# A change to a kernel

A Trainium2 kernel in raw Bass. Each change is traced through the code before it is run; then its result is given, and at the end why.

## The inputs

From the reference program:

~~~python
kernel_name = 'mk_seq_preln_d1_jaxref_r2_d8caa2'
_drawn_inputs = setup_inputs
def setup_inputs(seed: int=0):
    np.random.seed(seed)
    _w = jnp.asarray
    def _L0_attn_setup():
        import jax, jax.numpy as jnp
        import numpy as np
        EMBED_DIM = 512
        NUM_HEADS = 16
        HEAD_DIM = EMBED_DIM // NUM_HEADS
        FEATURE_EPS = 1e-06
        DEN_EPS = 1e-06
        key = jax.random.key(seed)
        k_x, k_qw, k_qb, k_ow, k_ob = jax.random.split(key, 5)
        b, l = (2, 1024)
        x = jax.random.normal(k_x, (b, l, EMBED_DIM), dtype=jnp.float32)
        s = 1.0 / np.sqrt(EMBED_DIM)
        qkv_w = jax.random.uniform(k_qw, (3 * EMBED_DIM, EMBED_DIM), minval=-s, maxval=s, dtype=jnp.float32)
        qkv_b = jax.random.uniform(k_qb, (3 * EMBED_DIM,), minval=-s, maxval=s, dtype=jnp.float32)
        out_w = jax.random.uniform(k_ow, (EMBED_DIM, EMBED_DIM), minval=-s, maxval=s, dtype=jnp.float32)
        out_b = jax.random.uniform(k_ob, (EMBED_DIM,), minval=-s, maxval=s, dtype=jnp.float32)
        return {'x': x, 'qkv_w': qkv_w, 'qkv_b': qkv_b, 'out_w': out_w, 'out_b': out_b}
    _L0_attn_in = _L0_attn_setup()
    def _L0_ffn_setup():
        import jax, jax.numpy as jnp
        import numpy as np
        EPS = 1e-05
        key = jax.random.key(seed)
        kx, kw, kb = jax.random.split(key, 3)
        B, S, K, N = (8, 4096, 512, 512)
        x = jax.random.normal(kx, (B, S, K), dtype=jnp.float32)
        W = jax.random.normal(kw, (N, K), dtype=jnp.float32) * 0.02
        weight_scale = jnp.maximum(jnp.max(jnp.abs(W), axis=1, keepdims=True) / 127.0, EPS)
        weight_int8 = jnp.clip(jnp.round(W / weight_scale), -128, 127).astype(jnp.int8)
        bias = jax.random.normal(kb, (N,), dtype=jnp.float32) * 0.01
        return {'x': x, 'weight_int8': weight_int8, 'weight_scale': weight_scale, 'bias': bias}
    _L0_ffn_in = _L0_ffn_setup()
    _d = {'L0_attn_x': _L0_attn_in['x'], 'L0_attn_qkv_w': _L0_attn_in['qkv_w'], 'L0_attn_qkv_b': _L0_attn_in['qkv_b'], 'L0_attn_out_w': _L0_attn_in['out_w'], 'L0_attn_out_b': _L0_attn_in['out_b'], 'L0_ffn_weight_int8': _L0_ffn_in['weight_int8'], 'L0_ffn_weight_scale': _L0_ffn_in['weight_scale'], 'L0_ffn_bias': _L0_ffn_in['bias']}
    _x0 = _d['L0_attn_x']
    _d['L0_attn_x'] = jax.random.normal(jax.random.fold_in(jax.random.key(seed), 1), (8, 1024, 512), dtype=_x0.dtype)
    del _x0
    return _d
def setup_inputs(seed=0):
    import zlib
    import numpy as np
    out = dict(_drawn_inputs(seed))
    spreads = {}
    factors = {'L0_attn_qkv_b': 3.677, 'L0_ffn_bias': 6.282}
    for name, (base, spread) in spreads.items():
        noise = np.random.default_rng([zlib.crc32(name.encode()), seed]).standard_normal(out[name].shape)
        drawn = base * np.exp(spread * noise) if base else spread * noise
        out[name] = jnp.asarray(drawn.astype(out[name].dtype))
    for name, factor in factors.items():
        out[name] = (out[name] * factor).astype(out[name].dtype)
    return out
~~~

## The kernel

This version passes the check below. Parts that the changes do not touch are left out, as marked.

~~~python
from contextlib import ExitStack
import numpy as np
import concourse.bass as bass
from concourse import mybir
ALU = mybir.AluOpType
ACT = mybir.ActivationFunctionType
AX = mybir.AxisListType
F32 = mybir.dt.float32
F32R = mybir.dt.float32r
BF16 = mybir.dt.bfloat16
F16 = mybir.dt.float16
I8 = mybir.dt.int8
I32 = mybir.dt.int32
P = 128
LN_EPS = 1e-05
FEATURE_EPS = 1e-06
DEN_EPS = 1e-06
SCALE_EPS = 1e-05
INT8_MAX = 127.0
SMALLEST = 1e-30
SCALE_FLOOR = 1e-20
EXPONENT_BITS = 0x7F800000
ROUND_MAGIC = 12582912.0
def build(nc, x, qkv_wt, qkv_b, qk_b, out_wt, out_b, ffn_wt, ffn_scale, ffn_bias, out):
    B, L, E = x.shape
    HEADS = 16
    D = E // HEADS
    EC = E // P
    CHUNK = P
    CB = L // CHUNK
    GROUP = 2
    GT = GROUP * CHUNK
    N = B * CB
    HG = HEADS // 4
    QK = 2 * HG
    VW = D + 1
    HB = HEADS // 2
    AHEAD = 2 * GROUP
    STACK_DMAS = 3 * 4
    LN_STEPS = 5
    WEIGHT_STEPS = 5
    FEATURE_STEPS = 10
    POWER_STEPS = 14
    OUT_STEPS = 6
    X_TOP = 2.0 ** 4
    W_TOP = 2.0 ** 10
    QK_TOP = X_TOP * W_TOP
    V_TOP = X_TOP * W_TOP
    OUT_TOP = 2.0 ** 10
    SCORE_TOP = 2.0 ** 13
    SCORE_FACTOR = SCORE_TOP / (D * QK_TOP ** 2)
    x_t = x.rearrange("b (c p) e -> (b c) p e", p=P)
    out_t = out.rearrange("b (c p) e -> (b c) p e", p=P)
    x1_spill = nc.dram_tensor("x1_spill", (N, P, E), F32, kind="Internal").ap()
    def tile_of(dram, n):
        return dram[n] if isinstance(n, int) else dram[bass.ds(n, 1)].rearrange("a p e -> (a p) e")
    with ExitStack() as top:
        def sem(name):
            return top.enter_context(nc.semaphore(name))
        def buf(stack, name, shape, dt=F32):
            return stack.enter_context(nc.sbuf_tensor(name, shape, dt))
# ... lines 62 to 68 left out
        RING = 2 * CB
# ... lines 70 to 78 left out
        wo_hi_done = sem("wo_hi_done")
        wo_lo_done = sem("wo_lo_done")
        wo_squared = sem("wo_squared")
        wo_sums_ready = sem("wo_sums_ready")
        wo_sums_read = sem("wo_sums_read")
        wo_bound_ready = sem("wo_bound_ready")
        out_step = sem("out_step")
# ... lines 86 to 118 left out
        kn_ready = sem("kn_ready")
# ... lines 120 to 134 left out
        def upto(b, c, per=1, k=None):
            return (b * CB + c) * per + (per if k is None else k)
        def upto_inner(b, c, per=1, k=None):
            return (b * (CB - 1) + c) * per + (per if k is None else k)
        def batches(eng, body):
            body(0, True, False)
            with eng.Fori(1, B - 1) as b:
                body(b, False, False)
            body(B - 1, False, True)
        with ExitStack() as one:
# ... lines 145 to 209 left out
            def bank(name, shape):
                return one.enter_context(nc.psum_tensor(name, shape, F32))
# ... lines 212 to 216 left out
            UNITS = [[("xt", 0)] + [("qk", i) for i in range(2, QK)],
# ... lines 218 to 221 left out
            def projections_of(c, last):
                units = [(c // GROUP + (2 if u in UNITS[1] and u[0] == "qk" else 1), u) for u in UNITS[c % GROUP][1:]]
                return [(g, u) for g, u in units if not (last and g >= CB // GROUP)]
# ... lines 225 to 230 left out
            def _(sp):
                def load_x(c):
                    sp.dma_start(xs[:, c, :], x_t[c]).then_inc(x_loaded[c], 16)
# ... lines 234 to 237 left out
                for c in range(GROUP, AHEAD):
                    load_x(c)
                sp.dma_start(wo_stage, out_wt.rearrange("(c p) n -> p c n", p=P)).then_inc(wo_loaded, 16)
                for c in range(AHEAD, CB):
                    load_x(c)
                def store_x1(b, c):
                    sp.wait_ge(x1_ready, upto(b, c))
                    sp.dma_start(tile_of(x1_spill, b * CB + c), xs[:, c % CB, :]).then_inc(x1_stored[c % CB], 16)
                def stack_parts(b, g, kq):
                    units = slice(kq * HG, (kq + 1) * HG)
                    for s, part in (((0, qk_hi), (1, qk_hi), (2, qk_lo)), ((0, qk_hi), (2, qk_hi), (1, qk_lo)))[kq]:
                        sp.wait_ge(qk_hi_done if part is qk_hi else qk_lo_done,
                                   upto(b, GROUP * g, QK // GROUP, (kq + 1) * HG))
                        for r in range(4):
                            sp.dma_start(stack[s * D:(s + 1) * D, g % 2, kq, r * HG:(r + 1) * HG, :],
                                         part[r * D:(r + 1) * D, units, :]).then_inc(stacked[kq], 16)
# ... lines 254 to 258 left out
                def body(b, first, last):
                    for c in range(CB):
                        if first and c == 1:
                            sp.wait_ge(wo_lo_done, 1)
                        if not (last and c // GROUP + 1 >= CB // GROUP):
                            stack_parts(b, c // GROUP + 1, c % GROUP)
                        move_x(b, c, first, last)
                        if last and c == CB - 2:
                            sp.wait_ge(v_ready, N)
                            for t in range(RING):
                                sp.dma_start(x1[t], x1_spill[t]).then_inc(x1_loaded[t], 16)
                def move_x(b, c, first, last):
                    if first and c == 0:
                        return
                    if last and c > 0:
                        return
                    store_x1(b, c - 1)
                    p = (c - 1) % CB
                    sp.wait_ge(x1_stored[p], (b if c == 0 else b + 1) * 16)
                    sp.wait_ge(x1_read, upto(b, c - 1))
                    sp.dma_start(xs[:, p, :], tile_of(x_t, b * CB + (c - 1 + CB))).then_inc(x_loaded[p], 16)
# ... lines 280 to 283 left out
            def _(pool):
# ... lines 285 to 291 left out
                def add_bias(b, c):
                    pool.wait_ge(xn_ready, upto(b, c))
                    pool.tensor_tensor(xs[:, c % CB, :], xs[:, c % CB, :], o_bias[:, :], ALU.add).then_inc(xb_ready, 1)
# ... lines 295 to 299 left out
                def add_eps(b, g):
                    for i in range(HG):
                        pool.wait_ge(qk_done, upto(b, GROUP * g, QK // GROUP, HG + i + 1))
                        pool.nop(nofuse=True)
                        pool.tensor_scalar(q_t[:, g % 2, i, :], q_t[:, g % 2, i, :], eps_scaled[:, 0:1], None, ALU.add
                                           ).then_inc(q_eps_done, 1)
                def split_values(b, c):
                    at = (slice(None), (c // GROUP) % 2, c % GROUP)
                    pool.wait_ge(v_hi_done, upto(b, c))
                    pool.tensor_tensor(v_lo[at], v1[at], v_hi[at], ALU.subtract).then_inc(v_lo_done, 1)
                add_eps(0, 0)
                for c in range(GROUP, AHEAD):
# ... lines 312 to 314 left out
                def body(b, first, last):
                    for c in range(CB):
                        for r in range(4):
                            pool.wait_ge(sc_low, upto(b, c, 4, r + 1))
                            pool.nop(nofuse=True)
                            for am in (am_hi, am_lo):
                                ins = pool.affine_select(out=am[:, r, :, :], in_=am[:, r, :, :], compare_op=ALU.is_ge,
                                                         fill=0.0, base=0, pattern=[[0, HG], [1, CHUNK]],
                                                         channel_multiplier=-1)
                            ins.then_inc(masked, 1)
                        if not (last and c >= CB - AHEAD):
                            add_bias(b, c + AHEAD)
                        g = c // GROUP + 1
                        if not (last and g >= CB // GROUP):
                            if c % GROUP == 0:
                                add_eps(b, g)
                            else:
                                for j in range(GROUP):
                                    split_values(b, GROUP * g + j)
                batches(pool, body)
            @block.tensor
            def _(pe):
                last_user = [None, None]
                def take_bank(b, kind, c, i):
                    n = unit_bank[(kind, c % GROUP if kind == "xt" else i)]
                    if last_user[n]:
                        was, wc, wi = last_user[n]
                        if was == "xt":
                            pe.wait_ge(xt_lo_done, upto(b, wc))
                        elif was == "qk":
                            pe.wait_ge(qk_done, upto(b, wc, QK // GROUP, wi + 1))
                        else:
                            pe.wait_ge(v_done, upto(b, wc))
                    last_user[n] = (kind, c, i)
                    return unit[:, n, :]
                def transpose_x(b, c):
                    dst = take_bank(b, "xt", c, 0)
                    pe.wait_ge(xn_ready, upto(b, c))
                    for i in range(EC):
                        mm = pe.transpose(dst[:, i * P:(i + 1) * P], xn[:, c % GROUP, i * P:(i + 1) * P], ident[:, :])
                    mm.then_inc(xt_ready, 1)
                def project_qk(b, g, i, dst=None):
                    f = ((i + HG) % QK) * P
                    if dst is None:
                        dst = take_bank(b, "qk", GROUP * g, i)
                    if i == 0:
                        pe.wait_ge(xt_lo_done, upto(b, GROUP * g + 1))
                    terms = [(k, wp, xp) for k in range(EC) for wp, xp in ((w_hi, xt_hi), (w_hi, xt_lo), (w_lo, xt_hi))]
                    for n, (k, wp, xp) in enumerate(terms):
                        mm = pe.matmul(dst[:, 0:GT], wp[:, k, f:f + P], xp[:, g % 2, k, :],
                                       start=(n == 0), stop=(n == len(terms) - 1))
                    mm.then_inc(qk_ready, 1)
                def project_v(b, g, j):
                    dst = take_bank(b, "v", GROUP * g + j, j)
                    terms = [(k, wp, xp) for k in range(EC) for wp, xp in ((w_hi, xt_hi), (w_lo, xt_hi), (w_hi, xt_lo))]
                    for n, (k, wp, xp) in enumerate(terms):
                        mm = pe.matmul(dst, xp[:, g % 2, k, j * P:(j + 1) * P], wp[:, k, 2 * E:3 * E],
                                       start=(n == 0), stop=(n == len(terms) - 1))
                    mm.then_inc(v_ready, 1)
                def project(b, g, u):
                    (project_qk if u[0] == "qk" else project_v)(b, g, u[1])
                def place(c):
                    return (c // GROUP) % 2, slice(c % GROUP * P, (c % GROUP + 1) * P)
# ... lines 378 to 388 left out
                                       start=True, stop=True)
                    mm.then_inc(sc_ready, 1)
                def transpose_attn(b, c):
                    pe.wait_ge(attn_ready, upto(b, c))
                    if c % CB < CB - 1:
                        pe.wait_ge(kn_copied, upto_inner(b, c))
                    for i in range(EC):
                        mm = pe.transpose(misc[:, i * P:(i + 1) * P],
                                          attn[:, 4 * i:4 * i + 4, :].rearrange("p h d -> p (h d)"), ident[:, :])
                    mm.then_inc(at_ready, 1)
                def project_out(b, c):
                    pe.wait_ge(at_lo_done, upto(b, c))
                    terms = [(k, wp, xp) for k in range(EC) for wp, xp in ((wo_hi, at_hi), (wo_lo, at_hi), (wo_hi, at_lo))]
                    for n, (k, wp, xp) in enumerate(terms):
                        mm = pe.matmul(misc[:, :], xp[:, k, :], wp[:, k, :], start=(n == 0), stop=(n == len(terms) - 1))
                    mm.then_inc(op_ready, 1)
                def transpose_keys(b, c, first):
                    par, at = place(c)
                    if not (first and c == 0):
                        pe.wait_ge(x1_ready, upto(b, c - 1))
                    for g in range(HG):
                        mm = pe.transpose(misc[:, g * P:(g + 1) * P], k_t[:, par, g, at], ident[:, :])
                    mm.then_inc(kn_ready, 1)
                def outputs(b, c, half, first):
                    par, at = place(c)
                    if not (first and c == 0):
                        pe.wait_ge(attn_ready, upto(b, c - 1))
                    if half == 0:
                        pe.wait_ge(v_lo_done, upto(b, c))
                        pe.wait_ge(masked, upto(b, c, 4))
                    clear = True
                    if c > 0:
                        pe.wait_ge(s_updated, upto_inner(b, c - 1, 2, half + 1))
                        for i in range(2):
                            g = 2 * half + i
                            pe.matmul(o[:, half, i * 4 * VW:(i + 1) * 4 * VW], q_t[:, par, g, at],
                                      state[:, g, :, :].rearrange("p h w -> p (h w)"),
# ... lines 426 to 435 left out
                def keys_values(b, c, half, first):
                    par, _at = place(c)
                    if half == 0:
                        pe.wait_ge(kn_copied, upto_inner(b, c))
                    if not (first and c == 0 and half == 0):
                        pe.wait_ge(s_updated, upto_inner(b, c, 2, half))
                    for i in range(2):
                        g = 2 * half + i
                        mm = pe.matmul(st[:, i * 4 * VW:(i + 1) * 4 * VW], kn[:, g, :],
                                       v1[:, par, c % GROUP, 4 * g:4 * g + 4, :].rearrange("p h w -> p (h w)"),
                                       start=True, stop=True)
                    mm.then_inc(st_ready, 1)
# ... lines 448 to 474 left out
                for k in range(EC):
                    mm = pe.matmul(misc[:, :], ones_bf[:, :], wo_squares[:, k, :], start=(k == 0), stop=(k == EC - 1))
                mm.then_inc(wo_sums_ready, 1)
                for i in range(2):
                    project(0, 1, ("qk", i))
                def body(b, first, last):
                    if not first:
                        for i in range(2):
                            last_user[unit_bank[("qk", i)]] = ("qk", GROUP, i)
                    for c in range(CB):
                        todo = projections_of(c, last)
                        def projections(n):
                            for g, u in todo[:n]:
                                project(b, g, u)
                            del todo[:n]
                        if not (last and c >= CB - AHEAD):
                            transpose_x(b, c + AHEAD)
                        scores(b, c, 0, first)
                        scores(b, c, 1, first)
                        if not (first and c == 0):
                            transpose_attn(b, c - 1)
                        projections(2 if c % GROUP == 0 else 1)
                        scores(b, c, 2, first)
                        scores(b, c, 3, first)
                        if c % GROUP == 1:
                            projections(1)
                        if first and c == 1:
                            pe.wait_ge(wo_lo_done, 1)
                        if not (first and c == 0):
                            project_out(b, c - 1)
                        projections(1)
                        if c < CB - 1:
                            transpose_keys(b, c, first)
                        outputs(b, c, 0, first)
                        if c % GROUP == 0:
                            projections(1)
                        outputs(b, c, 1, first)
                        if c < CB - 1:
                            keys_values(b, c, 0, first)
                        projections(len(todo))
                        if c < CB - 1:
                            keys_values(b, c, 1, first)
# ... lines 517 to 520 left out
            def _(act):
# ... lines 522 to 527 left out
                def ln_root(b, g):
                    act.wait_ge(ln_var, b * (CB // GROUP) + g + 1)
                    act.activation(sq[:, :], ve[:, :], ACT.Sqrt).then_inc(ln_sqrt, 1)
                def split_x(b, c):
                    act.wait_ge(xt_ready, upto(b, c))
                    act.activation(xt_hi[:, (c // GROUP) % 2, :, c % GROUP * P:(c % GROUP + 1) * P],
                                   unit[:, unit_bank[("xt", c % GROUP)], :].rearrange("p (c n) -> p c n", c=EC),
                                   ACT.Copy).then_inc(xt_hi_done, 1)
                def features(b, g, i, src=None):
                    f = (i + HG) % QK
                    act.wait_ge(qk_ready, upto(b, GROUP * g, QK // GROUP, i + 1))
                    if src is None:
                        src = unit[:, unit_bank[("qk", i)], :]
                    act.activation((k_t if i < HG else q_t)[:, g % 2, i % HG, :], src[:, 0:GT], ACT.Relu,
                                   bias=qk_bias_scaled[:, f:f + 1]).then_inc(qk_done, 1)
                def split_qk(b, g, units):
                    for i in units:
                        if i < HG:
                            act.wait_ge(qk_done, upto(b, GROUP * g, QK // GROUP, i + 1))
                            act.activation(qk_hi[:, i, :], k_t[:, g % 2, i, :], ACT.Identity, bias=eps_scaled[:, 1:2]
                                           ).then_inc(qk_hi_done, 1)
                        else:
                            act.wait_ge(q_eps_done, upto(b, GROUP * g, HG // GROUP, i - HG + 1))
                            act.activation(qk_hi[:, i, :], q_t[:, g % 2, i - HG, :], ACT.Copy).then_inc(qk_hi_done, 1)
                def split_values(b, c):
                    act.wait_ge(v_done, upto(b, c))
                    act.activation(v_hi[:, (c // GROUP) % 2, c % GROUP, :, :], v1[:, (c // GROUP) % 2, c % GROUP, :, :],
                                   ACT.Copy).then_inc(v_hi_done, 1)
                def copy_scores(b, c, r, first):
                    if r == 0 and not (first and c == 0):
                        act.wait_ge(o_ready, upto(b, c - 1, 2))
                    act.wait_ge(sc_ready, upto(b, c, 4, r + 1))
                    act.activation(am_hi[:, r, :, :], sc[:, r % 2, :, :], ACT.Copy, scale=SCORE_FACTOR).then_inc(sc_copied, 1)
                def split_attn(b, c):
                    act.wait_ge(at_ready, upto(b, c))
                    act.activation(at_hi[:, :, :], misc[:, :].rearrange("p (c n) -> p c n", c=EC),
                                   ACT.Copy).then_inc(at_hi_done, 1)
                ln_root(0, 0)
                act.wait_ge(w_loaded[0], 16)
# ... lines 567 to 571 left out
                act.wait_ge(sums_read, 3)
                act.activation(bounds[:, 0:3], sums[:, 0:3], ACT.Sqrt, scale=2.0 * E * 1.01).then_inc(bounds_ready, 1)
                act.wait_ge(power_step, WEIGHT_STEPS)
                for n in (1, 0, 2):
                    act.activation(w_hi[:, :, n * E:(n + 1) * E], stage[:, :, n * E:(n + 1) * E], ACT.Copy,
                                   scale=w_scale[:, n:n + 1]).then_inc(w_hi_done, 1)
                act.wait_ge(power_step, FEATURE_STEPS)
                features(0, 0, 0)
# ... lines 580 to 586 left out
                features(0, 0, HG, first_banks[HG])
                for i in range(HG + 1, QK):
                    features(0, 0, i, first_banks[i])
                    split_qk(0, 0, (i - 1,))
                split_qk(0, 0, (QK - 1,))
                act.wait_ge(w_lo_done, 3)
                act.wait_ge(qk_hi_done, QK)
                for s in (0, 2):
                    for r in range(4):
                        act.dma_start(stack[s * D:(s + 1) * D, 0, 1, r * HG:(r + 1) * HG, :],
                                      qk_hi[r * D:(r + 1) * D, HG:QK, :]).then_inc(stacked[1], 16)
                act.wait_ge(wo_loaded, 16)
                act.activation(wo_squares, wo_stage, ACT.Square).then_inc(wo_squared, 1)
                for j in range(GROUP):
                    split_values(0, j)
                ln_root(0, 2)
                for i in range(2):
                    features(0, 1, i)
                act.wait_ge(wo_sums_read, 1)
                act.activation(wo_bound[:, :], sums[:, 3:4], ACT.Sqrt, scale=1.01).then_inc(wo_bound_ready, 1)
                act.wait_ge(out_step, OUT_STEPS)
                act.activation(wo_hi[:, :, :], wo_stage, ACT.Copy, scale=wo_scale[:, 0:1]).then_inc(wo_hi_done, 1)
                act.wait_ge(pool_consts, 5)
                act.activation(ident_bf[:, :], ident[:, :], ACT.Copy).then_inc(ffn_w_ready, 1)
                def body(b, first, last):
                    for c in range(CB):
                        if not (last and c >= CB - AHEAD):
                            split_x(b, c + AHEAD)
                        more = not (last and c // GROUP + 1 >= CB // GROUP)
                        todo = [(g, u[1]) for g, u in projections_of(c, last) if u[0] == "qk"]
                        def next_features(n):
                            for g, i in todo[:n]:
                                features(b, g, i)
                            del todo[:n]
                        copy_scores(b, c, 0, first)
                        copy_scores(b, c, 1, first)
                        if not (first and c == 0):
                            split_attn(b, c - 1)
                        if more:
                            split_qk(b, c // GROUP + 1, (6, 7) if c % GROUP == 1 else (0, 1))
                        if c % GROUP == 0:
                            next_features(2)
                        copy_scores(b, c, 2, first)
                        copy_scores(b, c, 3, first)
                        if more and c % GROUP == 0:
                            split_qk(b, c // GROUP + 1, (2, 3))
                        if c % GROUP == 0:
                            next_features(1)
                        if c % GROUP == 1 and not (last and c // GROUP + 3 >= CB // GROUP):
                            ln_root(b, c // GROUP + 3)
                        if more and c % GROUP == 1:
                            for j in range(GROUP):
                                split_values(b, c + 1 + j)
                        if c < CB - 1:
                            act.wait_ge(kn_ready, upto_inner(b, c))
                            act.activation(kn[:, :, :], misc[:, :].rearrange("p (g n) -> p g n", g=HG),
                                           ACT.Identity, bias=kn_eps[:, 0:1], scale=SCORE_FACTOR).then_inc(kn_copied, 1)
                        next_features(1)
                        next_features(len(todo))
                        if more and c % GROUP == 0:
                            split_qk(b, c // GROUP + 1, (4, 5))
                        if last and c == CB - 2:
                            act.dma_start(ffn_i8, ffn_wt.rearrange("(c p) n -> p c n", p=P)).then_inc(consts_loaded[6], 16)
                        if last and c == CB - 1:
                            act.wait_ge(consts_loaded[6], 16)
                            act.activation(ffn_w[:, :, :], ffn_i8.bitcast(I8), ACT.Copy).then_inc(ffn_w_ready, 1)
                batches(act, body)
                split_attn(B - 1, CB - 1)
            @block.vector
            def _(dve):
                def ln_moments(b, g, first):
                    for j in range(GROUP):
                        c = GROUP * g + j
                        dve.wait_ge(x_loaded[c % CB], (b + c // CB + 1) * 16)
                        dve.bn_stats(stats[:, j, :], xs[:, c % CB, :]).then_inc(ln_stats, 1)
                    for j in range(GROUP):
                        dve.wait_ge(ln_stats, upto(b, GROUP * g + j))
                        dve.nop(nofuse=True)
                        dve.bn_aggr(mv[:, j, :], stats[:, j, :]).then_inc(ln_mv, 1)
                    dve.wait_ge(ln_mv, upto(b, GROUP * g + 1))
                    dve.tensor_scalar(ve[:, :], mv[:, :, 1], LN_EPS, None, ALU.add).then_inc(ln_var, 1)
                def ln_normalise(b, g):
                    n = b * (CB // GROUP) + g
                    dve.wait_ge(ln_sqrt, n + 1)
                    dve.reciprocal(r0[:, :], sq[:, :]).then_inc(ln_step, 1)
                    dve.wait_ge(ln_step, n * LN_STEPS + 1)
                    dve.tensor_tensor(t0[:, :], r0[:, :], r0[:, :], ALU.mult).then_inc(ln_step, 1)
                    dve.wait_ge(ln_step, n * LN_STEPS + 2)
                    dve.tensor_tensor(t1[:, :], t0[:, :], ve[:, :], ALU.mult).then_inc(ln_step, 1)
                    dve.wait_ge(ln_step, n * LN_STEPS + 3)
                    dve.tensor_scalar(t2[:, :], t1[:, :], -0.5 * X_TOP, 1.5 * X_TOP, ALU.mult, ALU.add).then_inc(ln_step, 1)
                    dve.wait_ge(ln_step, n * LN_STEPS + 4)
                    dve.tensor_tensor(rstd[:, :], r0[:, :], t2[:, :], ALU.mult).then_inc(ln_step, 1)
                    dve.wait_ge(ln_step, n * LN_STEPS + 5)
                    for j in range(GROUP):
                        c = GROUP * g + j
                        if not (isinstance(b, int) and b * CB + c < GROUP):
                            dve.wait_ge(xt_ready, upto(b, c - GROUP))
                        dve.tensor_scalar(xn[:, j, :], xs[:, c % CB, :], mv[:, j, 0:1], rstd[:, j:j + 1],
                                          ALU.subtract, ALU.mult).then_inc(xn_ready, 1)
                def split_x(b, c):
                    par, at = (c // GROUP) % 2, slice(c % GROUP * P, (c % GROUP + 1) * P)
                    dve.wait_ge(xt_hi_done, upto(b, c))
                    dve.tensor_tensor(xt_lo[:, par, :, at], unit[:, unit_bank[("xt", c % GROUP)], :].rearrange("p (c n) -> p c n", c=EC),
                                      xt_hi[:, par, :, at], ALU.subtract).then_inc(xt_lo_done, 1)
                def finish_values(b, g, i):
                    dve.wait_ge(v_ready, upto(b, GROUP * g + i))
                    dve.tensor_tensor(v1[:, g % 2, i, :, 0:D],
                                      unit[:, unit_bank[("v", i)], :].rearrange("p (h d) -> p h d", h=HEADS),
                                      v_bias_scaled[:, :].rearrange("p (h d) -> p h d", h=HEADS), ALU.add).then_inc(v_done, 1)
                def split_qk(b, g, units):
                    for i in units:
                        dve.wait_ge(qk_hi_done, upto(b, GROUP * g, QK // GROUP, i + 1))
                        if i < HG:
                            dve.scalar_tensor_tensor(out=qk_lo[:, i, :], in0=k_t[:, g % 2, i, :], scalar=eps_scaled[:, 1:2],
                                                     in1=qk_hi[:, i, :], op0=ALU.add, op1=ALU.subtract).then_inc(qk_lo_done, 1)
                        else:
                            dve.tensor_tensor(qk_lo[:, i, :], q_t[:, g % 2, i - HG, :], qk_hi[:, i, :], ALU.subtract
                                              ).then_inc(qk_lo_done, 1)
                def split_scores(b, c, r):
                    dve.wait_ge(sc_copied, upto(b, c, 4, r + 1))
                    dve.scalar_tensor_tensor(out=am_lo[:, r, :, :], in0=sc[:, r % 2, :, :], scalar=SCORE_FACTOR,
                                             in1=am_hi[:, r, :, :], op0=ALU.mult, op1=ALU.subtract).then_inc(sc_low, 1)
                def split_attn(b, c):
                    dve.wait_ge(at_hi_done, upto(b, c))
                    dve.tensor_tensor(at_lo[:, :, :], misc[:, :].rearrange("p (c n) -> p c n", c=EC),
                                      at_hi[:, :, :], ALU.subtract).then_inc(at_lo_done, 1)
                def residual(b, c):
                    dve.wait_ge(op_ready, upto(b, c))
                    dve.wait_ge(xb_ready, upto(b, c))
                    dve.scalar_tensor_tensor(out=xs[:, c % CB, :], in0=misc[:, :], scalar=out_unscale[:, 0:1], in1=xs[:, c % CB, :],
                                             op0=ALU.mult, op1=ALU.add).then_inc(x1_ready, 1)
                def x1_moments(b, c):
                    p = c % CB
                    dve.wait_ge(x1_ready, upto(b, c))
                    dve.bn_stats(stats2[:, :], xs[:, p, :]).then_inc(stats2_ready, 1)
                    dve.wait_ge(stats2_ready, upto(b, c))
                    dve.tensor_reduce(recent_stats[:, p, 2:3], xs[:, p, :], AX.X, ALU.max)
                    dve.bn_aggr(recent_stats[:, p, 0:2], stats2[:, :])
                    dve.tensor_reduce(recent_stats[:, p, 3:4], xs[:, p, :], AX.X, ALU.min).then_inc(x1_read, 1)
                def keep_stats(b):
                    dve.wait_ge(x1_read, upto(b, CB - 1))
                    dst = all_stats[:, b] if isinstance(b, int) else all_stats[:, bass.ds(b, 1)].rearrange("p a c s -> p (a c) s")
                    dve.tensor_copy(dst, recent_stats[:, :, :]).then_inc(batch_stats, 1)
                def den_max(b, c):
                    dve.wait_ge(o_ready, upto(b, c, 2))
                    dve.tensor_scalar(den[:, :, :], o[:, :, 0:HB * VW].rearrange("p a (h w) -> p a h w", w=VW)[:, :, :, D],
                                      den_eps[:, 0:1], None, ALU.max).then_inc(den_ready, 1)
                def den_reciprocal(b, c):
                    dve.wait_ge(den_ready, upto(b, c))
                    dve.reciprocal(rden[:, :, :], den[:, :, :]).then_inc(rden_ready, 1)
                def normalise(b, c, first):
                    if not (first and c == 0):
                        dve.wait_ge(at_ready, upto(b, c - 1))
                    dve.wait_ge(rden_ready, upto(b, c))
                    dve.tensor_tensor(attn[:, :, :].rearrange("p (a h) d -> p a h d", a=2),
                                      o[:, :, 0:HB * VW].rearrange("p a (h w) -> p a h w", w=VW)[:, :, :, 0:D],
                                      rden[:, :, :].unsqueeze(3).to_broadcast([P, 2, HB, D]), ALU.mult).then_inc(attn_ready, 1)
                def add_to_state(b, c, half):
                    dve.wait_ge(st_ready, upto_inner(b, c, 2, half + 1))
                    if c > 0:
                        dve.wait_ge(s_updated, upto_inner(b, c - 1, 2, half + 1))
                    for r in range(4):
                        own = state[D * r:D * (r + 1), 2 * half:2 * half + 2, r, :]
                        new = st[D * r:D * (r + 1), 0:8 * VW].rearrange("p (g h w) -> p g h w", g=2, h=4)[:, :, r, :]
                        if c == 0:
                            ins = dve.tensor_copy(own, new)
                        else:
                            ins = dve.tensor_tensor(own, new, own, ALU.add)
                    ins.then_inc(s_updated, 1)
                ln_moments(0, 0, True)
                ln_normalise(0, 0)
# ... lines 759 to 765 left out
                for n, src in enumerate(sum_banks):
                    dve.tensor_reduce(sums[:, n:n + 1], src, AX.X, ALU.max).then_inc(sums_read, 1)
                n = [0]
                def step(ins):
                    n[0] += 1
                    ins.then_inc(power_step, 1)
                    dve.wait_ge(power_step, n[0])
                dve.wait_ge(bounds_ready, 1)
# ... lines 774 to 786 left out
                def split_weights(i, k):
                    dve.wait_ge(w_hi_done, i + 1)
                    dve.scalar_tensor_tensor(out=w_lo[:, :, k * E:(k + 1) * E], in0=stage[:, :, k * E:(k + 1) * E],
                                             scalar=w_scale[:, k:k + 1], in1=w_hi[:, :, k * E:(k + 1) * E],
                                             op0=ALU.mult, op1=ALU.subtract).then_inc(w_lo_done, 1)
                split_weights(0, 1)
                ln_moments(0, 1, True)
# ... lines 794 to 796 left out
                split_weights(2, 2)
                split_qk(0, 0, (1,))
                step(dve.tensor_scalar(v_scale[:, :], inverse[:, 2:3], V_TOP, None, ALU.mult))
                step(dve.tensor_scalar(a_scale[:, :], inverse[:, 0:1], inverse[:, 1:2], SCORE_TOP / D, ALU.mult, ALU.mult))
                step(dve.tensor_scalar(den_eps[:, :], a_scale[:, :], DEN_EPS, None, ALU.mult))
                dve.wait_ge(consts_loaded[1], 16)
                step(dve.tensor_scalar(v_bias_scaled[:, :], v_bias[:, :], v_scale[:, 0:1], None, ALU.mult))
                assert n[0] == POWER_STEPS
                split_qk(0, 0, (2, 3))
                for c in range(GROUP, AHEAD):
                    split_x(0, c)
                split_qk(0, 0, (4, 5))
                dve.wait_ge(pool_consts, 5)
                finish_values(0, 0, 0)
                split_qk(0, 0, (6, 7))
                finish_values(0, 0, 1)
                ln_moments(0, 2, True)
                ln_normalise(0, 2)
                dve.wait_ge(wo_sums_ready, 1)
                dve.tensor_reduce(sums[:, 3:4], misc[:, :], AX.X, ALU.max).then_inc(wo_sums_read, 1)
                m = [0]
                def out_of(ins):
                    m[0] += 1
                    ins.then_inc(out_step, 1)
                    dve.wait_ge(out_step, m[0])
                dve.wait_ge(wo_bound_ready, 1)
                out_of(dve.tensor_scalar(wo_bound[:, :], wo_bound[:, :], SMALLEST, None, ALU.max))
                out_of(dve.tensor_scalar(wo_power[:, :].bitcast(I32), wo_bound[:, :].bitcast(I32), EXPONENT_BITS, None, ALU.bitwise_and))
                out_of(dve.reciprocal(wo_inverse[:, :], wo_power[:, :]))
                out_of(dve.tensor_scalar(wo_scale[:, :], wo_inverse[:, :], OUT_TOP, None, ALU.mult))
                out_of(dve.tensor_scalar(out_unscale[:, :], wo_power[:, :], 1.0 / OUT_TOP, None, ALU.mult))
                out_of(dve.tensor_scalar(out_unscale[:, :], powers[:, 2:3], out_unscale[:, 0:1], 1.0 / V_TOP, ALU.mult, ALU.mult))
                assert m[0] == OUT_STEPS
                dve.wait_ge(wo_hi_done, 1)
                dve.scalar_tensor_tensor(out=wo_lo[:, :, :], in0=wo_stage, scalar=wo_scale[:, 0:1], in1=wo_hi[:, :, :],
                                         op0=ALU.mult, op1=ALU.subtract).then_inc(wo_lo_done, 1)
                def body(b, first, last):
                    for c in range(CB):
                        g = c // GROUP + 1
                        more = not (last and g >= CB // GROUP)
                        next_ln = c % GROUP == 1 and not (last and g + 2 >= CB // GROUP)
                        if not (last and c >= CB - AHEAD):
                            split_x(b, c + AHEAD)
                        split_scores(b, c, 0)
                        split_scores(b, c, 1)
                        if not (first and c == 0):
                            split_attn(b, c - 1)
                        if more:
                            split_qk(b, g, (6, 7) if c % GROUP == 1 else (0, 1))
                        if more and c % GROUP == 1:
                            finish_values(b, g, 0)
                        split_scores(b, c, 2)
                        split_scores(b, c, 3)
                        if next_ln:
                            ln_moments(b, g + 2, first)
                        if more and c % GROUP == 1:
                            finish_values(b, g, 1)
                        if not (first and c == 0):
                            residual(b, c - 1)
                        if more and c % GROUP == 0:
                            split_qk(b, g, (2, 3))
                        if next_ln:
                            ln_normalise(b, g + 2)
                        if c % GROUP == 0 and not (first and c == 0):
                            x1_moments(b, c - 1)
                            if c == 0:
                                keep_stats(b - 1)
                        den_max(b, c)
                        den_reciprocal(b, c)
                        normalise(b, c, first)
                        if c < CB - 1:
                            add_to_state(b, c, 0)
                        if c % GROUP == 1 and not (last and c == CB - 1):
                            x1_moments(b, c - 1)
                        if c < CB - 1:
                            add_to_state(b, c, 1)
                        if more and c % GROUP == 0:
                            split_qk(b, g, (4, 5))
                batches(dve, body)
                split_attn(B - 1, CB - 1)
# ... lines 877 to 880 left out
        with ExitStack() as two:
            ROUNDS = N // RING
            DEEP = 4
            BIAS_STEPS = 6
            def seen(i, t):
                return i * RING + (t + 1)
# ... lines 887 to 918 left out
            tp = [two.enter_context(nc.psum_tensor(f"tp{i}", [P, 2 * EC, P], BF16)) for i in range(DEEP)]
            acc = [two.enter_context(nc.psum_tensor(f"acc{i}", [P, E], F32)) for i in range(DEEP)]
# ... lines 921 to 938 left out
            def rounds(eng, body):
                body(0, True, False)
                with eng.Fori(1, ROUNDS - 1) as i:
                    body(i, False, False)
                body(ROUNDS - 1, False, True)
            def tile_x1(t, last):
                return xs[:, t - (RING - CB), :] if last and t >= RING - CB else x1[t]
            def wait_x1(eng, i, t, last):
                if not (last and t >= RING - CB):
                    eng.wait_ge(x1_loaded[t], (i + 1) * 16)
            @block2.sync
            def _(sp):
                def store(i, t):
                    sp.wait_ge(res_ready, seen(i, t))
                    sp.dma_start(tile_of(out_t, i * RING + t), res[:, t % RING, :]).then_inc(res_stored[t % RING], 16)
                def reload(i, t):
                    sp.dma_start(x1[t], tile_of(x1_spill, i * RING + t)).then_inc(x1_loaded[t], 16)
# ... lines 956 to 968 left out
            def _(pool):
# ... lines 970 to 975 left out
                pool.wait_ge(row_max_ready, 1)
                pool.partition_all_reduce(all_max[:, :], row_max[:, :], P, bass.bass_isa.ReduceOp.max).then_inc(all_max_ready, 1)
                def add_residual(i, t, first, last):
                    wait_x1(pool, i, t, last)
                    pool.wait_ge(y_ready, seen(i, t))
                    if not first:
                        pool.wait_ge(res_stored[t % RING], i * 16)
                    pool.tensor_tensor(res[:, t % RING, :], y[:, t % DEEP, :], tile_x1(t, last), ALU.add).then_inc(res_ready, 1)
                def body(i, first, last):
                    for t in range(RING):
                        add_residual(i, t, first, last)
                rounds(pool, body)
            @block2.tensor
            def _(pe):
                def transpose(i, t, first):
                    pe.wait_ge(xq_ready, seen(i, t))
                    if not (first and t < DEEP):
                        pe.wait_ge(xq_t_ready, seen(i, t - DEEP))
                    for k in range(EC):
                        mm = pe.transpose(tp[t % DEEP][:, k, :], xq[:, t % DEEP, k * P:(k + 1) * P], ident_bf[:, :])
                    mm.then_inc(tp_ready, 1)
                def multiply(i, t, first):
                    pe.wait_ge(xq_t_ready, seen(i, t))
                    if not (first and t < DEEP):
                        pe.wait_ge(y_ready, seen(i, t - DEEP))
                    for k in range(EC):
                        pe.matmul(acc[t % DEEP][:, :], xq_t[:, t % DEEP, k, :], ffn_w[:, k, :], start=(k == 0), stop=False)
                    if first and t == 0:
                        pe.wait_ge(one_row_ready, 4)
                        pe.wait_ge(bias_step, BIAS_STEPS)
                    pe.matmul(acc[t % DEEP][:, :], one_row[:, :], fb_parts[:, :], start=False, stop=True).then_inc(acc_ready, 1)
                pe.wait_ge(ffn_w_ready, 2)
                LAG = 2
                def body(i, first, last):
                    for t in range(RING):
                        transpose(i, t, first)
                        if not (first and t < LAG):
                            multiply(i, t - LAG, first)
# ... lines 1014 to 1017 left out
            def _(act):
                act.dma_start(fb_row[:, :], ffn_bias.partition_broadcast(P)).then_inc(consts_loaded[5], 16)
                act.dma_start(dq_row[:, :], ffn_scale.rearrange("n a -> (n a)").partition_broadcast(P)).then_inc(consts_loaded[4], 16)
                act.wait_ge(step2, 1)
                act.activation(sq_all[:, :], ve_all[:, :], ACT.Sqrt).then_inc(root_ready, 1)
                act.wait_ge(affine_ready, 2)
                def fetch(i, first):
                    if not first:
                        act.wait_ge(u_ready, seen(i, -1))
                    src = affine[:, i] if isinstance(i, int) else affine[:, bass.ds(i, 1)].rearrange("p a s c -> p (a s) c")
                    act.activation(cur[:, :, :], src, ACT.Copy).then_inc(cur_ready, 1)
                    act.wait_ge(cur_ready, i + 1)
                def scale_tile(i, t, first, last):
                    wait_x1(act, i, t, last)
                    if not (first and t < DEEP):
                        act.wait_ge(xq_ready, seen(i, t - DEEP))
                    act.activation(u[:, t % DEEP, :], tile_x1(t, last), ACT.Identity, bias=cur[:, 1, t:t + 1],
                                   scale=cur[:, 0, t:t + 1]).then_inc(u_ready, 1)
                def turn_out(i, t, first):
                    act.wait_ge(tp_ready, seen(i, t))
                    if not (first and t < DEEP):
                        act.wait_ge(acc_ready, seen(i, t - DEEP))
                    act.activation(xq_t[:, t % DEEP, :, :], tp[t % DEEP][:, 0:EC, :], ACT.Copy).then_inc(xq_t_ready, 1)
                OUT_LAG = 2
                def body(i, first, last):
                    fetch(i, first)
                    for t in range(RING):
                        scale_tile(i, t, first, last)
                        if not (first and t < OUT_LAG):
                            turn_out(i, t - OUT_LAG, first)
# ... lines 1048 to 1051 left out
            def _(dve):
                def col(k):
                    return all_stats[:, :, :, k].rearrange("p b c -> p (b c)")
                n = [0]
                def after():
                    dve.wait_ge(step2, n[0])
                def step(ins):
                    n[0] += 1
                    ins.then_inc(step2, 1)
# ... lines 1061 to 1102 left out
                def bias_of(ins):
                    m[0] += 1
                    ins.then_inc(bias_step, 1)
                    dve.wait_ge(bias_step, m[0])
# ... lines 1107 to 1113 left out
                def quantise(i, t, first):
                    dve.wait_ge(u_ready, seen(i, t))
                    if not (first and t < DEEP):
                        dve.wait_ge(tp_ready, seen(i, t - DEEP))
                    dve.tensor_scalar(xq[:, t % DEEP, :], u[:, t % DEEP, :], ROUND_MAGIC, ROUND_MAGIC, ALU.add, ALU.subtract
                                      ).then_inc(xq_ready, 1)
                def scale_back(i, t, first):
                    dve.wait_ge(acc_ready, seen(i, t))
                    if not (first and t < DEEP):
                        dve.wait_ge(res_ready, seen(i, t - DEEP))
                    dve.tensor_tensor(y[:, t % DEEP, :], acc[t % DEEP][:, :], dq[:, :], ALU.mult).then_inc(y_ready, 1)
                dve.wait_ge(dq_ready, 1)
                BACK = 3
                def body(i, first, last):
                    for t in range(RING):
                        quantise(i, t, first)
                        if not (first and t < BACK):
                            scale_back(i, t - BACK, first)
# ... lines 1132 to 1134 left out
def kernel(L0_attn_x, L0_attn_qkv_w, L0_attn_qkv_b, L0_attn_out_w, L0_attn_out_b, L0_ffn_weight_int8,
# ... lines 1136 to 1139 left out
    E = L0_attn_x.shape[-1]
# ... lines 1141 to 1152 left out
    ins = [nc.dram_tensor(name, a.shape, mybir.dt.from_np(a.dtype), kind="ExternalInput").ap() for name, a in arrays.items()]
    out = nc.dram_tensor("out", arrays["x"].shape, F32, kind="ExternalOutput").ap()
# ... lines 1155 to 1158 left out
~~~

## The check

Each version is built for the chip and then run in the instruction-level simulator with its race detector on. The run must end, and the outputs must be finite and agree with the reference within bounds. A version can fail by a data race, a semaphore race, a deadlock, NaN or inf, wrong values, a read of memory that it has not written, or a refusal by the build. The simulator fills memory that was never written with NaN and refuses most reads of bytes that still belong to an earlier tile.

## Change 1, to the kernel above

~~~diff
--- before.py
+++ after.py
@@ -602,10 +602,6 @@
                 ln_root(0, 2)
                 for i in range(2):
                     features(0, 1, i)
-                act.wait_ge(wo_sums_read, 1)
-                act.activation(wo_bound[:, :], sums[:, 3:4], ACT.Sqrt, scale=1.01).then_inc(wo_bound_ready, 1)
-                act.wait_ge(out_step, OUT_STEPS)
-                act.activation(wo_hi[:, :, :], wo_stage, ACT.Copy, scale=wo_scale[:, 0:1]).then_inc(wo_hi_done, 1)
                 act.wait_ge(pool_consts, 5)
                 act.activation(ident_bf[:, :], ident[:, :], ACT.Copy).then_inc(ffn_w_ready, 1)
                 def body(b, first, last):
@@ -641,6 +637,11 @@
                             act.wait_ge(kn_ready, upto_inner(b, c))
                             act.activation(kn[:, :, :], misc[:, :].rearrange("p (g n) -> p g n", g=HG),
                                            ACT.Identity, bias=kn_eps[:, 0:1], scale=SCORE_FACTOR).then_inc(kn_copied, 1)
+                        if first and c == 0:
+                            act.wait_ge(wo_sums_read, 1)
+                            act.activation(wo_bound[:, :], sums[:, 3:4], ACT.Sqrt, scale=1.01).then_inc(wo_bound_ready, 1)
+                            act.wait_ge(out_step, OUT_STEPS)
+                            act.activation(wo_hi[:, :, :], wo_stage, ACT.Copy, scale=wo_scale[:, 0:1]).then_inc(wo_hi_done, 1)
                         next_features(1)
                         next_features(len(todo))
                         if more and c % GROUP == 0:
@@ -812,24 +813,25 @@
                 finish_values(0, 0, 1)
                 ln_moments(0, 2, True)
                 ln_normalise(0, 2)
-                dve.wait_ge(wo_sums_ready, 1)
-                dve.tensor_reduce(sums[:, 3:4], misc[:, :], AX.X, ALU.max).then_inc(wo_sums_read, 1)
-                m = [0]
-                def out_of(ins):
-                    m[0] += 1
-                    ins.then_inc(out_step, 1)
-                    dve.wait_ge(out_step, m[0])
-                dve.wait_ge(wo_bound_ready, 1)
-                out_of(dve.tensor_scalar(wo_bound[:, :], wo_bound[:, :], SMALLEST, None, ALU.max))
-                out_of(dve.tensor_scalar(wo_power[:, :].bitcast(I32), wo_bound[:, :].bitcast(I32), EXPONENT_BITS, None, ALU.bitwise_and))
-                out_of(dve.reciprocal(wo_inverse[:, :], wo_power[:, :]))
-                out_of(dve.tensor_scalar(wo_scale[:, :], wo_inverse[:, :], OUT_TOP, None, ALU.mult))
-                out_of(dve.tensor_scalar(out_unscale[:, :], wo_power[:, :], 1.0 / OUT_TOP, None, ALU.mult))
-                out_of(dve.tensor_scalar(out_unscale[:, :], powers[:, 2:3], out_unscale[:, 0:1], 1.0 / V_TOP, ALU.mult, ALU.mult))
-                assert m[0] == OUT_STEPS
-                dve.wait_ge(wo_hi_done, 1)
-                dve.scalar_tensor_tensor(out=wo_lo[:, :, :], in0=wo_stage, scalar=wo_scale[:, 0:1], in1=wo_hi[:, :, :],
-                                         op0=ALU.mult, op1=ALU.subtract).then_inc(wo_lo_done, 1)
+                def scale_out():
+                    dve.wait_ge(wo_sums_ready, 1)
+                    dve.tensor_reduce(sums[:, 3:4], misc[:, :], AX.X, ALU.max).then_inc(wo_sums_read, 1)
+                    m = [0]
+                    def out_of(ins):
+                        m[0] += 1
+                        ins.then_inc(out_step, 1)
+                        dve.wait_ge(out_step, m[0])
+                    dve.wait_ge(wo_bound_ready, 1)
+                    out_of(dve.tensor_scalar(wo_bound[:, :], wo_bound[:, :], SMALLEST, None, ALU.max))
+                    out_of(dve.tensor_scalar(wo_power[:, :].bitcast(I32), wo_bound[:, :].bitcast(I32), EXPONENT_BITS, None, ALU.bitwise_and))
+                    out_of(dve.reciprocal(wo_inverse[:, :], wo_power[:, :]))
+                    out_of(dve.tensor_scalar(wo_scale[:, :], wo_inverse[:, :], OUT_TOP, None, ALU.mult))
+                    out_of(dve.tensor_scalar(out_unscale[:, :], wo_power[:, :], 1.0 / OUT_TOP, None, ALU.mult))
+                    out_of(dve.tensor_scalar(out_unscale[:, :], powers[:, 2:3], out_unscale[:, 0:1], 1.0 / V_TOP, ALU.mult, ALU.mult))
+                    assert m[0] == OUT_STEPS
+                    dve.wait_ge(wo_hi_done, 1)
+                    dve.scalar_tensor_tensor(out=wo_lo[:, :, :], in0=wo_stage, scalar=wo_scale[:, 0:1], in1=wo_hi[:, :, :],
+                                             op0=ALU.mult, op1=ALU.subtract).then_inc(wo_lo_done, 1)
                 def body(b, first, last):
                     for c in range(CB):
                         g = c // GROUP + 1
@@ -855,6 +857,8 @@
                             residual(b, c - 1)
                         if more and c % GROUP == 0:
                             split_qk(b, g, (2, 3))
+                        if first and c == 0:
+                            scale_out()
                         if next_ln:
                             ln_normalise(b, g + 2)
                         if c % GROUP == 0 and not (first and c == 0):
~~~

### Trace

1. Hunks in the diff's order.
- Activation preamble: removes the wait on `wo_sums_read`, the Sqrt into `wo_bound`, the wait on `out_step` and the copy into `wo_hi`.
- Activation `body`: puts those four lines under `if first and c == 0`, after the `kn` copy that reads `misc`.
- Vector preamble: wraps the reduce of `misc` into `sums[:, 3:4]`, the six `out_of` steps and the `wo_lo` split in `scale_out()`.
- Vector `body`: calls `scale_out()` at `first and c == 0`, after `split_qk(b, g, (2, 3))` and before `den_max`.
- The tensor, sync and pool queues are unchanged. No shape or buffer changes.

2. Activation preamble removal. After `features(0, 1, i)` for i = 0, 1, the queue now goes to `pool_consts` and `ident_bf`. `ident_bf` does not depend on `wo_hi`, and `ffn_w_ready` still gets its first increment here and its second in the last batch. The removed increments of `wo_bound_ready` and `wo_hi_done` come back once each in the body, so both still end at 1. This closes on counts.

3. Can the new Activation position deadlock? At c = 0 the order is `split_x(0, 4)`, `copy_scores` 0 and 1, `split_qk` (0, 1), two features, `copy_scores` 2 and 3, `split_qk` (2, 3), one feature, the wait `kn_ready >= 1`, the `kn` copy, then the wait `wo_sums_read >= 1`.
- `kn_ready` comes from `transpose_keys(0, 0, True)`. The tensor queue reaches it after scores 0 to 3 and `projections(2)` plus `projections(1)`.
- The three features that Activation owes before that point match those three projections at most.
- The vector work those steps can use (`split_x(0, 4)` and four `split_scores`) precedes `scale_out()` in the vector queue.

The waits inside `scores` are partly left out, but the printed flow has no cycle.

4. The handshake inside `scale_out()`. The vector engine reduces and raises `wo_sums_read` to 1; Activation writes `wo_bound` and raises `wo_bound_ready`; the vector engine does six `out_of` steps, each waiting on its own count, so `out_step` reaches 6 = `OUT_STEPS`. Activation then writes `wo_hi`, and `wo_hi_done >= 1` releases the `wo_lo` split. Neither engine waits on a later item of the other. The handshake completes.

5. Consumers of the moved results. `project_out(0, 0)` runs at c = 1 after `pe.wait_ge(wo_lo_done, 1)`. `residual(0, 0)` reads `out_unscale` at c = 1, in vector order after `dve.wait_ge(out_step, m[0])` has seen all six. The sync queue waits on `wo_lo_done` at c = 1, before `stack_parts(0, 1, 1)`. Whether `wo_stage` shares bytes with another buffer lies in omitted declarations and is not decided here. The sync wait does not hold up anything needed for `scale_out()`: at c = 0 that queue only does `stack_parts(0, 1, 0)`, whose units 0 to 3 of `qk_hi` and `qk_lo` are made before `scale_out()`. No fault shows among the printed consumers.

6. The moved read of `misc`. The writer is the tensor preamble: `pe.matmul(misc[:, :], ones_bf[:, :], wo_squares[:, k, :], ...)`, then `mm.then_inc(wo_sums_ready, 1)`. The reader is `dve.tensor_reduce(sums[:, 3:4], misc[:, :], AX.X, ALU.max)` after `dve.wait_ge(wo_sums_ready, 1)`. So write-before-read holds. The open question is what stops the next writer of `misc` from starting before that read is over.

7. The next writer in tensor order. At c = 0 of the first batch, `transpose_attn` and `project_out` are skipped by `not (first and c == 0)`. The next access is `transpose_keys(0, 0, True)`, which does `pe.transpose(misc[:, g * P:(g + 1) * P], ...)` for g = 0 to 3: columns 0 to 511, all that the reduce reads. Its only wait, on `x1_ready`, is skipped by the same condition. No printed tensor wait names `wo_sums_read`.

8. Did something indirect cover this before, and does it still? Before the change, the reduce stood ahead of every `split_scores` in the vector queue. A tensor wait on a later vector increment, such as `sc_low` or the `xt_lo_done` of `split_x(0, 4)`, could therefore imply that the reduce was finished. After the change, the reduce follows `split_x(0, 4)`, all four `split_scores` (`sc_low` = 4) and `split_qk` (0, 1) and (2, 3). None of those increments implies the reduce any longer.

9. Could the projections of c = 0 supply the edge instead? `take_bank` can wait on `xt_lo_done`, `qk_done` or `v_done`. `qk_done` is raised by Activation, which reaches the wait on `wo_sums_read` only after `kn_ready`, that is after the transposes. The vector increments of the other two up to that point come from the preamble or from `split_x(0, 4)`, all before the reduce. `scores` has omitted waits, but a wait there for the moved reduce would have to use a signal raised after it; the printed lines show none. The write and the read are unordered.

10. A second pair on the same bank. Activation's `kn` copy reads `misc` after `kn_ready >= 1` and before its wait on `wo_sums_read`. The vector reduce needs only `wo_sums_ready`. Neither read waits for the other, so two engines may read one PSUM bank in the same quadrants together. The Trainium skill's PSUM page counts reads against reads, and a tensor write against a vector read, as collisions that the hardware does not arbitrate.

11. The value effect. If the transposes land first, `sums[:, 3:4]` holds the maximum of transposed keys instead of the weight sums, and `wo_scale` follows from it. That may or may not leave the output within bounds, since a power-of-two scale is undone by `out_unscale`. It is secondary to the unordered access itself.

12. Weighing. Handshake, counts and consumers hold. The missing edge between `transpose_keys(0, 0, True)` and the moved `tensor_reduce` exists on every schedule, and the read-read pair with the `kn` copy is also unordered. Both are met in the first chunk, before any output is made. The forecast is a data race on the `misc` bank.

Verdict before the run: it fails with a data race (chance of passing: 4 in 100).

### Result

The version failed with a data race.

~~~text
PsumBankConflict: PSUM bank conflict (core 0): DVE READ(misc) and the earlier PE WRITE(misc) both use PSUM bank 7, partitions 0-31, and nothing orders them: the earlier instruction is PE instruction #239 and engine DVE is only synchronized with PE instructions through #223.
Prior Instruction I-1714 :  PE Matmult out=[dt.float32@misc_set+384:[[512, 128], [1, 128]]] in=[dt.float32@ident_set:[[128, 128], [1, 128]], dt.float32@k_t_set+768:[[2048, 128], [1, 128]]] start_tensor_calc=True stop_tensor_calc=True is_transpose=True tile_size=(128, 128) tile_position=(0, 0)  update:S[kn_ready]++1
Current Instruction I-7297 : DVE TensorReduce wait:S[wo_sums_ready]>=1 out=[dt.float32@sums_set+3:[[4, 128], [1, 1]]] in=[dt.float32@misc_set:[[512, 128], [1, 512]]] op=AluOpType.max axis=AxisListType.X  update:S[wo_sums_read]++1
~~~

## Trying a fix

Step 7 found it, steps 8 and 9 confirm it: PE #239 is the transpose raising `kn_ready`; DVE's TensorReduce is synchronized with PE only through #223. The first `transpose_keys` must wait for `wo_sums_read`; through `kn_ready` that also orders step 10's pair.

~~~diff
--- before.py
+++ after.py
@@ -407,4 +407,6 @@
                     if not (first and c == 0):
                         pe.wait_ge(x1_ready, upto(b, c - 1))
+                    else:
+                        pe.wait_ge(wo_sums_read, 1)
                     for g in range(HG):
                         mm = pe.transpose(misc[:, g * P:(g + 1) * P], k_t[:, par, g, at], ident[:, :])
~~~

The reduce now ends before the transposes overwrite `misc`, and the `kn` copy follows them. The new risk is a cycle: before the reduce, the vector queue needs four `sc_copied` and `qk_hi` units 0 to 3, whose scores and projections precede the transposes in the tensor queue. Activation makes them before waiting on `kn_ready`, so no cycle shows. `wo_sums_read` still ends at 1. Left-out aliases of `wo_stage` remain a smaller risk. Chance of passing: 90 in 100.

The patched version passed the check.

The run confirms that the wait orders the first transposes behind the moved reduce without a deadlock, and that no aliasing of `wo_stage` fails the check; the patched version was not run on a chip. It cures the fault and keeps the change whole. In the first chunk the transposes now wait for the reduce, and so for the vector work queued ahead of it. No other printed place needs mending.

## Why change 1 failed

The Trainium skill's PSUM page decides it: accesses of two engines to one bank and quadrant must be ordered. In the passing kernel the reduce stood before every `split_scores`, and Activation waited for `wo_sums_read` before its `body`. A tensor wait on later work of either queue likely carried the order, in `take_bank` or in left-out lines of `scores`. The change moves the reduce behind that vector work and Activation's wait behind the `kn` copy, and the first `transpose_keys` waits for neither.

On a chip, that page reports, such a collision is not arbitrated, and the reduce may take transposed keys for sums.

The trace in hindsight. Steps 7 and 8 decided it: the skipped wait, and the vector increments that no longer imply the reduce. Step 8 leaves out Activation's old wait on `wo_sums_read` ahead of `body`, which could have carried the order as well. Step 8's account of the old cover and the statement about `scores` in step 9 rest partly on left-out lines; the message settles that no wait there orders the pair. The message does not name step 10's second pair, the `kn` copy reading `misc` beside the reduce; in the patched version `kn_ready` follows the transposes, which wait for the reduce. Step 11's effect on the output was not shown, since the run stopped at the conflict; the message does put the last transpose before the reduce in the simulated run.

To carry over. When an access to a shared PSUM bank is moved later on its engine's queue, check that the next access of another engine to that bank and quadrant is still ordered after it, directly or through a signal raised later, especially where a first-trip condition skips the usual wait.
